# A change to a kernel

A Trainium2 kernel in raw Bass. Each change is traced through the code before it is run; then its result is given, and at the end why.

## The inputs

From the reference program:

~~~python
kernel_name = 'mk_prb_d4_jaxref_r8_6cdce6'
~~~

The reference program's inputs, by name, type and shape:

~~~text
L0_attn_x: float32 [2, 512, 256]
L0_attn_q_kernel: float32 [256, 256]
L0_attn_k_kernel: float32 [256, 64]
L0_attn_v_kernel: float32 [256, 64]
L0_attn_out_kernel: float32 [256, 256]
L0_ffn_router_w: float32 [256, 8]
L0_ffn_w1: float32 [8, 256, 512]
L0_ffn_v1: float32 [8, 256, 512]
L0_ffn_w2: float32 [8, 512, 256]
L1_attn_wq: float32 [256, 256]
L1_attn_bq: float32 [256]
L1_attn_wk: float32 [256, 256]
L1_attn_bk: float32 [256]
L1_attn_wv: float32 [256, 256]
L1_attn_bv: float32 [256]
L1_attn_wo: float32 [256, 256]
L1_attn_bo: float32 [256]
L1_ffn_SU_ug: float32 [256]
L1_ffn_SU_dp: float32 [1024]
L1_ffn_Wscale_ug: float32 [2048]
L1_ffn_Wscale_dp: float32 [256]
L1_ffn_W_up: float32 [1024, 256]
L1_ffn_W_gate: float32 [1024, 256]
L1_ffn_W_down: float32 [256, 1024]
L2_attn_Wq: float32 [256, 256]
L2_attn_bq: float32 [256]
L2_attn_Wk: float32 [256, 256]
L2_attn_bk: float32 [256]
L2_attn_Wv: float32 [256, 256]
L2_attn_bv: float32 [256]
L2_attn_Wo: float32 [256, 256]
L2_attn_bo: float32 [256]
L2_ffn_Wg: float32 [8, 256]
L2_ffn_W1: float32 [8, 128, 256]
L2_ffn_W2: float32 [8, 256, 128]
L2_ffn_W3: float32 [8, 128, 256]
L2_ffn_bias: float32 [8]
L3_attn_W_qkvz: float32 [256, 12288]
L3_attn_W_ba: float32 [256, 64]
L3_attn_conv_kernel: float32 [4, 1, 8192]
L3_attn_A_log: float32 [32]
L3_attn_dt_bias: float32 [32]
L3_attn_norm_weight: float32 [128]
L3_attn_W_out: float32 [4096, 256]
L3_ffn_lut: float32 [16]
L3_ffn_gate_idx: int32 [688, 256]
L3_ffn_up_idx: int32 [688, 256]
L3_ffn_down_idx: int32 [256, 688]
~~~

## The kernel

This version passes the check below. Parts that the changes do not touch are left out, as marked.

~~~python
from contextlib import ExitStack
import numpy as np
import concourse.bass as bass
from concourse import mybir
F32 = mybir.dt.float32
I32 = mybir.dt.int32
U32 = mybir.dt.uint32
ALU = mybir.AluOpType
ACT = mybir.ActivationFunctionType
AX = mybir.AxisListType
P = 128
B, T, C = 2, 512, 256
# ... lines 13 to 15 left out
NH, HD = 16, 16
HP = 32
HG = P // HP
NG = NH // HG
BANK = 512
class Stage:
    stale = []
    def __init__(self, nc, name):
        self.nc, self.name, self.ctx, self.sem_ctx, self.sems = nc, name, ExitStack(), ExitStack(), []
# ... lines 25 to 37 left out
    def buf(self, name, shape, dtype=F32):
        return self.ctx.enter_context(self.nc.sbuf_tensor(f"{self.name}_{name}", shape, dtype))
    def sem(self, name):
        self.sems.append(self.sem_ctx.enter_context(self.nc.semaphore(f"{self.name}_{name}")))
        return self.sems[-1]
def layer_norm(nc, name, ps, x, xn, mean_of, ident, ahead=None):
    with Stage(nc, name) as s:
# ... lines 45 to 52 left out
        with nc.Block() as block:
# ... lines 54 to 100 left out
            def _(act):
# ... lines 102 to 108 left out
                for b in range(B):
                    of = slice(b * ST, (b + 1) * ST)
                    act.wait_ge(var_ready, b + 1)
                    act.activation(rstd[:, of], ps[:, B + b, of], ACT.Sqrt,
                                   bias=eps[:, 0:1]).then_inc(std_ready, 1)
# ... lines 114 to 118 left out
    def __init__(self, s, d, weights, first, entries, buf=None):
        self.weights, self.first, self.d = weights, first, d
        buf = buf or s.buf
# ... lines 122 to 149 left out
        self.sums = nc.dram_tensor(name + "_sums", (self.places + (SLOT_TILES if apart else 1) * P, C), F32).ap()
        self.wr = s.buf("wr", [P, KC, E_ALL])
        self.bias = s.buf("expert_bias", [P, E_ALL])
# ... lines 153 to 163 left out
        self.over, self.tiles = s.buf("over", [P, E_ALL, E_ALL]), s.buf("tiles", [P, E_ALL])
# ... lines 165 to 169 left out
        self.row = s.buf("row", [P, TOP, TT, ROW])
# ... lines 171 to 234 left out
        of = ps[:, bank, :].rearrange("p (t c) -> p t c", c=C)
# ... lines 236 to 336 left out
def rope_and_experts(nc, whole, ps, d, x, xn, ident, looked_up):
    with Stage(nc, "a0") as s:
# ... lines 339 to 341 left out
        XS = 4
        E_ROW = 2 * KC * FF + FT * C
        arena = -(-nc.sbuf_base // 64) * 64
        def at(name, shape, kb, dtype=F32):
# ... lines 346 to 412 left out
        with nc.Block() as block:
# ... lines 414 to 457 left out
            def _(pe):
# ... lines 459 to 541 left out
                def gate(i, e):
                    pe.wait_ge(xt_ready, i + 1)
                    if i < E_ALL:
                        pe.wait_ge(w_loaded[i], 3 * 16)
                    if i >= 2:
                        pe.wait_ge(silu_ready, i - 1)
                    up(i, e, 0, H1, h_psum)
# ... lines 549 to 646 left out
            def _(act):
                def take_std(r):
# ... lines 649 to 651 left out
                    act.activation(rstd[:, r, :], ps[:, RMS_BANK[r], 0:ST], ACT.Sqrt, bias=eps[:, 0:1],
                                   scale=1.0 / C).then_inc(std_ready, 1)
# ... lines 654 to 667 left out
                for n in range(HG * GROUPS):
# ... lines 669 to 671 left out
                    act.activation(probs[:, n % PROBS, :], ps[:, score_bank[n], :], ACT.Exp,
                                   scale=HD ** -0.5).then_inc(probs_ready, 1)
# ... lines 674 to 690 left out
                def take_y(i):
# ... lines 692 to 694 left out
                    act.activation(y[:, i % 2, :], ps[:, Y + i % 2, 0:C], ACT.Copy,
                                   scale=xs[:, i % XS, C:C + 1]).then_inc(y_ready, 1)
# ... lines 697 to 707 left out
            def _(pool):
# ... lines 709 to 717 left out
                def turn_by_cos(t):
# ... lines 719 to 722 left out
                    pool.tensor_tensor(by_cos[:, t % 2, :], qk[:, b * NG + g, kind, :],
                                       turned[:, 0, t // NG, :], ALU.mult).then_inc(cos_done, 1)
# ... lines 725 to 745 left out
            def _(dve):
# ... lines 747 to 763 left out
                def turn_tables(r):
# ... lines 765 to 767 left out
                    for c in range(2):
                        dve.tensor_tensor(turned[:, c, r, :], rope[:, c, :], ps[:, RMS_BANK[r], :],
                                          ALU.mult).then_inc(turned_ready, 1)
                def turn_by_sin(t):
# ... lines 772 to 776 left out
                    dve.tensor_tensor(by_sin[:, t % 2, :], ps[:, SWAP_BANK + t % 2, :],
                                      turned[:, 1, t // NG, :], ALU.mult).then_inc(sin_done, 1)
# ... lines 779 to 794 left out
                def weigh_heads(i):
# ... lines 796 to 798 left out
                    dve.tensor_tensor(heads[:, i, :], mixed[:, i % 2, :], recip[:, i % 2, :],
                                      ALU.mult).then_inc(heads_ready, 1)
# ... lines 801 to 804 left out
                def gate(i):
                    dve.wait_ge(up_psum, i + 1)
                    dve.wait_ge(silu_ready, i + 1)
                    if i >= 2:
                        dve.wait_ge(gt_psum, i - 1)
                    dve.tensor_tensor(gated[:, i % 2, :], act_h[:, i % 2, :], ps[:, H3 + i % 2, :],
                                      ALU.mult).then_inc(gated_ready, 1)
# ... lines 812 to 832 left out
def alibi_attention(nc, ps, d, x, xn, norm, then):
    with Stage(nc, "a1") as s:
# ... lines 835 to 885 left out
        with nc.Block() as block:
# ... lines 887 to 1022 left out
            def _(act):
                def take_q(i):
                    act.wait_ge(q_psum, i + 1)
                    act.activation(q_all[:, i, :], ps[:, Q_BANK, :], ACT.Identity,
                                   bias=side[:, i % NG:i % NG + 1]).then_inc(q_ready, 1)
                def take_k(i):
                    act.wait_ge(k_psum, i + 1)
                    act.activation(k_all[:, i, :], ps[:, K_BANK, :], ACT.Identity,
                                   bias=bk[:, i % NG:i % NG + 1]).then_inc(k_taken, 1)
                def take_top(i):
# ... lines 1033 to 1035 left out
                    act.activation(top_rows[:, i % 2, :], ps[:, Q_BANK, :], ACT.Copy).then_inc(top_taken, 1)
                def take_v(t):
# ... lines 1038 to 1040 left out
                    act.activation(values[:, 2 * t:2 * t + 2, :, 0:HD],
                                   ps[:, K_BANK, :].rearrange("p (t h e) -> p t h e", t=2, h=NH),
                                   ACT.Copy).then_inc(v_taken, 1)
# ... lines 1044 to 1055 left out
                def copy_mixed(i):
# ... lines 1057 to 1059 left out
                    act.activation(mixed[:, i % 2, :], ps[:, Q_BANK + i % 2, :], ACT.Copy).then_inc(mixed_ready, 1)
                for n in range(ALL_UNITS):
# ... lines 1062 to 1065 left out
                    act.activation(probs[:, n % RING, :, 0:(ST - kt) * P], ps[:, banks(ALL_UNITS + n), 0:(ST - kt) * P],
                                   ACT.Exp, scale=HD ** -0.5).then_inc(probs_ready, 1)
# ... lines 1068 to 1071 left out
            def _(pool):
# ... lines 1073 to 1098 left out
                for i in range(NI):
                    pool.wait_ge(mixed_ready, i + 1)
                    pool.wait_ge(recip_ready, ST * (i + 1))
                    pool.tensor_tensor(heads[:, i, :], mixed[:, i % 2, :], recip[:, i % 2, :],
                                       ALU.mult).then_inc(heads_ready, 1)
# ... lines 1104 to 1148 left out
def linear_and_experts(nc, whole, ps, d, x, xn, ident, norm):
    with Stage(nc, "a2") as s:
        w = s.buf("w", [P, 3, KC, C])
        wo, bias, bo = s.buf("wo", [P, KC, C]), s.buf("bias", [P, 3, KC]), s.buf("bo", [P, KC])
# ... lines 1153 to 1156 left out
        def load(sp):
            route.load_first(sp)
            sp.dma_start(w[:, :, :, :], d["a2_w"].rearrange("q (k p) n -> p q k n", p=P)).then_inc(loaded, 16)
            sp.dma_start(bias[:, :, :], d["a2_bias"]).then_inc(loaded, 16)
# ... lines 1161 to 1194 left out
        with nc.Block() as block:
# ... lines 1196 to 1312 left out
            def _(act):
# ... lines 1314 to 1318 left out
                for t in range(NT):
# ... lines 1320 to 1322 left out
                    if kind == 2:
                        act.activation(val[:, m * B + b, :], at, ACT.Identity,
                                       bias=bias[:, kind, m:m + 1]).then_inc(val_ready, 1)
                        continue
                    act.activation(expo[:, n, :], at, ACT.Exp, bias=bias[:, kind, m:m + 1]).then_inc(exp_ready, 1)
                    act.activation(relu[:, n, :], at, ACT.Relu, bias=bias[:, kind, m:m + 1]).then_inc(relu_ready, 1)
                    n += 1
                def take_x(i):
# ... lines 1331 to 1333 left out
                    act.activation(xt[:, i % DEEP, :, :].rearrange("p k t -> p (k t)"), ps[:, XT[i % 2], 0:C],
                                   ACT.Copy).then_inc(xt_ready, 1)
# ... lines 1336 to 1340 left out
                def take_y(i):
# ... lines 1342 to 1344 left out
                    act.activation(y[:, i % YS, :], ps[:, Y[i % 2], 0:C], ACT.Copy,
                                   scale=xs[:, i, C:C + 1]).then_inc(y_ready, 1)
# ... lines 1347 to 1365 left out
            def _(dve):
# ... lines 1367 to 1378 left out
                for n in range(KC * B):
                    dve.wait_ge(phi_ready, n + 1)
                    dve.wait_ge(val_ready, n + 1)
                    dve.tensor_tensor(val[:, n, :], expo[:, n, :], val[:, n, :], ALU.mult).then_inc(kv_ready, 1)
                for n in range(KC * B):
                    dve.wait_ge(kv_ready, n + 1)
                    dve.tensor_tensor_scan(total[:, n, :], ones[:, :], val[:, n, :], 0.0,
                                           ALU.mult, ALU.add).then_inc(total_ready, 1)
                for n in range(KC * B):
                    phi(KC * B + n)
                for b in range(B):
                    for m in range(KC):
# ... lines 1391 to 1393 left out
                        dve.scalar_tensor_tensor(total[:, n, :], expo[:, KC * B + n, :], HD ** -0.5,
                                                 total[:, n, :], ALU.mult, ALU.mult).then_inc(ctx_ready, 1)
# ... lines 1396 to 1401 left out
                def gate(i):
                    dve.wait_ge(silu_ready, i + 1)
                    if i >= DEEP:
                        dve.wait_ge(gt_psum, i - DEEP + 1)
                    dve.tensor_tensor(gated[:, i % DEEP, :], act_h[:, i % 2, :], ps[:, H[i % 2], FF:2 * FF],
                                      ALU.mult).then_inc(gated_ready, 1)
# ... lines 1408 to 1434 left out
        self.gate, self.up = s.buf("w_gate", [P, KC, self.INTER]), s.buf("w_up", [P, KC, self.INTER])
# ... lines 1436 to 1444 left out
        for to, of in ((self.su_ug, "f1_su_ug"), (self.had, "hadamard"), (self.su_dp, "f1_su_dp"),
                       (self.sc_up, "f1_sc_up"), (self.sc_gate, "f1_sc_gate"), (self.sc_dp, "f1_sc_dp")):
            sp.dma_start(to[:, :], d[of]).then_inc(self.small, 16)
        sp.dma_start(self.raw[:, :, :], d["f1_w_down"].rearrange("(f p) n -> p f n", p=P)).then_inc(self.down_loaded, 16)
        for to, of in ((self.gate, "f1_w_gate"), (self.up, "f1_w_up")):
# ... lines 1450 to 1452 left out
        for n, (of, to) in enumerate(((self.raw, self.mid), (self.mid, self.raw), (self.raw, self.mid))):
# ... lines 1454 to 1460 left out
def hadamard_layer(nc, s, ps, d, x, xn, looked_up, weights):
# ... lines 1462 to 1478 left out
    with nc.Block() as block:
# ... lines 1480 to 1520 left out
        def _(act):
            for q in range(4):
                act.wait_ge(w_psum, q + 1)
                act.activation(w_down[:, 2 * q:2 * q + 2, :].rearrange("p f n -> p (f n)"), ps[:, 4 + q, :],
                               ACT.Copy, scale=1.0 / 32).then_inc(w_ready, 1)
            for n in range(KC * B):
                act.wait_ge(xh_psum, n + 1)
                act.activation(xh[:, n // B, n % B * T:(n % B + 1) * T], ps[:, n, :], ACT.Copy,
                               scale=1.0 / 16).then_inc(xh_ready, 1)
            act.wait_ge(small, 6 * 16)
            for t in range(TILES):
                act.wait_ge(up_ready, t + 1)
                act.activation(act_h[:, t % 2, :], ps[:, t % 2, :], ACT.Silu,
                               scale=sc_gate[:, t // B:t // B + 1]).then_inc(silu_ready, 1)
        @block.vector
        def _(dve):
            dve.wait_ge(small, 6 * 16)
            dve.tensor_tensor(sc_both[:, :], sc_up[:, :], su_dp[:, :], ALU.mult).then_inc(both_ready, 1)
            for k in range(KC):
                dve.tensor_scalar(signed[:, k, :], xn[:, k, :], su_ug[:, k:k + 1], None,
                                  ALU.mult).then_inc(signed_ready, 1)
# ... lines 1542 to 1546 left out
            for t in range(TILES):
# ... lines 1548 to 1551 left out
                dve.scalar_tensor_tensor(gated[:, t % 4, :], ps[:, 2 + t % 2, :], sc_both[:, f:f + 1],
                                         act_h[:, t % 2, :], ALU.mult, ALU.mult).then_inc(gated_ready, 1)
                for n in (2 * t, 2 * t + 1):
                    look.unit(dve, n, n, LUT // 2 + n // 4)
            for b in range(B):
                dve.wait_ge(down_done, TILES - B + b + 1)
                for m in range(KC):
                    part = x[:, m, b * T:(b + 1) * T]
                    dve.scalar_tensor_tensor(part, ps[:, 4 + b * KC + m, :], sc_dp[:, m:m + 1], part,
                                             ALU.mult, ALU.add).then_inc(added, 1)
KH, VPK = 16, 2
VH = KH * VPK
TAPS = 4
CH = T // P
PR = B * VPK
def delta_and_looked_up(nc, ps, d, x, xn, norm, looked_up):
    K_G, K_NBETA, K_BETA, K_NEG, K_LEFT, K_END, K_GC = range(7)
# ... lines 1569 to 1571 left out
    F_TILES = WF * B
    W = CH * KH
    SB = 16
# ... lines 1575 to 1580 stand in the diff
    g_dram = nc.dram_tensor("a3_g_dram", (TT * VH, P), F32).ap()
    with Stage(nc, "a3") as s:
        w_ba, dt_bias, a_log = s.buf("w_ba", [P, KC, 2 * VH]), s.buf("dt_bias", [P, VH]), s.buf("a_log", [P, VH])
# ... lines 1584 to 1592 left out
        w_qkv, w_z = s.buf("w_qkv", [P, KC, 4 * P]), s.buf("w_z", [P, KC, VPK * P])
        w_out = s.buf("w_out", [P, VPK, C])
# ... lines 1595 to 1620 left out
        zs = s.buf("zs", [P, 2, TT, VPK * P])
        low, decay, grown = (s.buf(n, [P, PR, P]) for n in ("low", "decay", "grown"))
        gc_turned, gc_rows = s.buf("gc_turned", [P, 2, P]), s.buf("gc_rows", [P, 2, PR, P])
        v0, v0_off = s.buf("v0", [P, 3, PR, P]), s.buf("v0_off", [P, 3, PR, HP])
# ... lines 1625 to 1631 stand in the diff
        xf, sq, xnorm, out_t = (s.buf(n, [P, PR, P]) for n in ("xf", "sq", "xnorm", "out_t"))
        sums, var, rstd = s.buf("sums", [P, PR]), s.buf("var", [P, PR]), s.buf("rstd", [P, PR])
        act_h = [of[:, :, :].rearrange("p r t -> p (r t)") for of in (sq, out_t)]
# ... lines 1635 to 1638 left out
        def sems(*names):
            return [s.sem(n) for n in names]
        (filled,) = sems("filled")
        (filled_raw, cleared) = sems("filled_raw", "cleared")
        (ba_ready, g_act, g_step, sums_ready, gates_ready) = sems(
            "ba_ready", "g_act", "g_step", "sums_ready", "gates_ready")
        (proj_ready, raw_ready, conv_step, conv_ready, qkv_ready, z_ready, zs_ready) = sems(
            "proj_ready", "raw_ready", "conv_step", "conv_ready", "qkv_ready", "z_ready", "zs_ready")
        (kq_ready, vrow_psum, krow_psum, low_ready, decay_ready, grown_ready) = sems(
            "kq_ready", "vrow_psum", "krow_psum", "low_ready", "decay_ready", "grown_ready")
        (gc_psum, gc_turned_ready, gc_stored) = sems("gc_psum", "gc_turned_ready", "gc_stored")
        gc_loaded = sems("gc_loaded0", "gc_loaded1")
        (at_ready, v0_ready, qg_ready, vrow_ready, krow_ready) = sems(
            "at_ready", "v0_ready", "qg_ready", "vrow_ready", "krow_ready")
        (v0_stored, off_loaded, l_loaded, sub_step, sub_done, t_stored, t_loaded, widened) = sems(
            "v0_stored", "off_loaded", "l_loaded", "sub_step", "sub_done", "t_stored", "t_loaded", "widened")
        (wa_psum, wa_ready, a_psum, za_ready, tb_ready, wb_psum, wb_ready, b_psum) = sems(
            "wa_psum", "wa_ready", "a_psum", "za_ready", "tb_ready", "wb_psum", "wb_ready", "b_psum")
        (zh_ready, th_ready, wc_psum, wc_ready, c_psum, inv_ready) = sems(
            "zh_ready", "th_ready", "wc_psum", "wc_ready", "c_psum", "inv_ready")
        (ks_psum, rest_ready, x_psum, vnew_ready, o_psum, ds_psum, state_ready) = sems(
            "ks_psum", "rest_ready", "x_psum", "vnew_ready", "o_psum", "ds_psum", "state_ready")
# ... lines 1661 to 1666 stand in the diff
        SMALL = 13
        BG, BK, BT, BO, BW, BZ, BH, BR = range(8)
        PROJ = (BW, BZ, BH)
# ... lines 1670 to 1676 left out
        def bank(n):
            return ps[:, n, :].rearrange("p (r t) -> p r t", r=PR)
        def narrow(n):
            return ps[:, n, 0:PR * HP].rearrange("p (r t) -> p r t", r=PR)
        def upper(n):
            return ps[:, n, PR * P // 2:].rearrange("p (r t) -> p r t", r=PR)
        def lower(n):
            return ps[:, n, 0:PR * P // 2].rearrange("p (r t) -> p r t", r=PR)
        def gate(kind, w, r):
            tt, vh = r // VPK * CH + w % CH, w // CH * VPK + r % VPK
            return gates[:, kind * TT + tt, vh:vh + 1]
# ... lines 1688 to 1706 left out
        with nc.Block() as block:
            @block.sync
            def _(sp):
                def load_gates(w):
# ... lines 1711 to 1715 left out
                    sp.dma_start(gc_rows[:, w % 2, :, :].rearrange("p (b v) t -> p b v t", b=B),
                                 rows.partition_broadcast(P)).then_inc(gc_loaded[w % 2], 16)
                def spread(w):
                    sp.wait_ge(v0_ready, PR * (w + 1))
                    sp.dma_start(v_dram[w % 2, 0:P * PR * P].rearrange("(p r c) -> p r c", p=P, r=PR),
                                 v0[:, w % 3, :, :]).then_inc(v0_stored, 16)
                    if w >= 1:
                        sp.wait_ge(off_loaded, 64 * w)
                    for k in range(4):
                        of = slice(k * HP, k * HP + SB)
                        sp.dma_start(v0_off[of, w % 3, :, SB:],
                                     v0[of, w % 3, :, k * HP + SB:(k + 1) * HP]).then_inc(off_loaded, 16)
# ... lines 1728 to 1782 left out
            def _(pe):
# ... lines 1784 to 1801 left out
                def part(w, n):
# ... lines 1803 to 1805 left out
                    if n % 2 == 0:
                        at = bg_parts.index(parts[n])
                        if at:
# ... lines 1809 to 1814 stand in the diff
                    g, t = parts[n]
                    if t < 8:
                        project(g, t, (BG, BK)[n % 2])
                    else:
                        project_z(g, t - 8, (BG, BK)[n % 2])
                def make_scores(w):
                    before = parts_of(w - 3)
                    if before:
# ... lines 1823 to 1828 stand in the diff
                    for b in range(B):
                        mm = pe.matmul(bank(BK)[:, 2 * b:2 * b + 2, :], chunk(w, 1, b),
                                       qkv[:, w // CH % 2, 0:2, b, w % CH * P:(w % CH + 1) * P],
                                       start=True, stop=True)
                    mm.then_inc(kq_ready, 1)
                def turn_values(w):
# ... lines 1835 to 1838 left out
                    for r in range(PR):
                        mm = pe.transpose(bank(BT)[:, r, :], chunk(w, 2 + r % VPK, r // VPK), ident[:, :])
# ... lines 1841 to 1846 left out
                def join_a(w):
# ... lines 1848 to 1851 left out
                    for r in range(PR):
                        for q in Q4:
                            mm = pe.matmul(narrow(BW)[q, r, :], v0_off[q, w % 3, r, :], t_wide[q, 1, r, :],
                                           start=True, stop=True)
                    mm.then_inc(wa_psum, 1)
                def close_a(w):
                    pe.wait_ge(wa_ready, w + 1)
# ... lines 1859 to 1864 stand in the diff
                    for r in range(PR):
                        for k in range(3):
                            q, at_col = Q4[k], Q4[k % 2]
                            mm = pe.matmul(lower(BH)[q, r, at_col], t_wide[q, 0, r, :], wa[q, r, :],
                                           start=True, stop=True)
                    mm.then_inc(a_psum, 1)
                def join_b(w):
                    pe.wait_ge(tb_ready, w + 1)
                    for r in range(PR):
                        for k in (0, 2):
                            mm = pe.matmul(narrow(BW)[Q4[k + 1], r, :], v0[Q4[k], w % 3, r, Q4[k + 1]],
                                           tb[Q4[k], r, :], start=True, stop=True)
                    mm.then_inc(wb_psum, 1)
                def close_b(w):
                    pe.wait_ge(wb_ready, w + 1)
                    pe.wait_ge(za_ready, w + 1)
                    for r in range(PR):
                        for k in (0, 2):
                            pe.matmul(bank(BZ)[Q4[k], r, Q4[k + 1]], wb[Q4[k + 1], r, :], za[Q4[k + 1], r, :],
                                      start=True, stop=True)
                        mm = pe.matmul(lower(BH)[Q4[1], r, Q4[0]], za[Q4[1], r, :], wb[Q4[1], r, :],
                                       start=True, stop=True)
# ... lines 1887 to 1902 stand in the diff
                        pe.wait_ge(ot_ready, w - 1)
                    if w % CH == 0:
                        return
                    pe.wait_ge(state_ready, PR * grown_before(w))
                    for b in range(B):
                        mm = pe.matmul(bank(BR)[:, VPK * b:VPK * (b + 1), :], chunk(w, 1, b),
                                       state[:, VPK * b:VPK * (b + 1), :], start=True, stop=True)
                    mm.then_inc(ks_psum, 1)
                def solve(w):
                    if w % CH == 0:
                        pe.wait_ge(vrow_ready, w + 1)
                    else:
                        pe.wait_ge(rest_ready, PR * grown_before(w))
                    pe.wait_ge(inv_ready, w + 1)
                    for r in range(PR):
                        right = v_row[:, w % 4, r, :] if w % CH == 0 else rest[:, r, :]
                        mm = pe.matmul(bank(BR)[:, r, :], inv[:, w % 2, r, :], right, start=True, stop=True)
                    mm.then_inc(x_psum, 1)
# ... lines 1921 to 1953 left out
                def project_out(w):
# ... lines 1955 to 1961 left out
                    for m in range(KC):
                        for v in range(VPK):
                            mm = pe.matmul(bank(BO)[:, B * m:B * (m + 1), :], w_out[:, v, m * P:(m + 1) * P],
                                           out_t[:, v::VPK, :], start=v == 0, stop=v == VPK - 1)
# ... lines 1966 to 2096 left out
            def _(act):
                def copy_raw(g, t, of):
# ... lines 2099 to 2102 left out
                    act.activation(raw[:, mt, b, TAPS - 1:], ps[:, of, :], ACT.Copy).then_inc(raw_ready, 1)
# ... lines 2104 to 2111 left out
                def part(w, n):
                    parts = parts_of(w)
                    if n < len(parts):
                        g, t = parts[n]
                        if t < 8:
# ... lines 2117 to 2122 stand in the diff
                def grow(w):
                    act.wait_ge(gc_loaded[w % 2], 16 * (w // 2 + 1))
                    if w >= 1:
                        act.wait_ge(qg_ready, w)
                    act.activation(grown[:, :, :], gc_rows[:, w % 2, :, :], ACT.Exp).then_inc(grown_ready, 1)
                def make_values(w):
                    act.wait_ge(vrow_psum, w + 1)
                    act.activation(v_row[:, w % 4, :, :], bank(BT), ACT.Copy).then_inc(vrow_ready, 1)
                def make_keys(w):
                    act.wait_ge(krow_psum, w + 1)
                    for r in range(PR):
                        act.activation(k_row[:, w % 4, r, :], bank(BT)[:, r // VPK, :], ACT.Copy,
                                       scale=gate(K_LEFT, w, r)).then_inc(krow_ready, 1)
                def copy_tb(w):
                    act.wait_ge(a_psum, w + 1)
                    act.activation(tb[0:3 * HP, :, :], lower(BH)[0:3 * HP, :, 0:HP], ACT.Copy).then_inc(tb_ready, 1)
                def copy_wb(w):
                    act.wait_ge(wb_psum, w + 1)
# ... lines 2141 to 2150 stand in the diff
                def new_values(w):
                    act.wait_ge(x_psum, w + 1)
                    for r in range(PR):
                        act.activation(v_new[:, r, :], bank(BR)[:, r, :], ACT.Copy,
                                       scale=gate(K_BETA, w, r)).then_inc(vnew_ready, 1)
# ... lines 2156 to 2162 left out
                def copy_out(w):
# ... lines 2164 to 2166 left out
                    act.activation(out_t[:, :, :], bank(BR), ACT.Copy, scale=nw[:, 0:1]).then_inc(ot_ready, 1)
# ... lines 2168 to 2173 left out
                act.activation(a_log[:, :], a_log[:, :], ACT.Exp).then_inc(g_act, 1)
# ... lines 2175 to 2177 left out
                act.activation(z_b[:, :, :], z_b[:, :, :], ACT.Exp, scale=-1.0).then_inc(g_act, 1)
                act.wait_ge(g_act, 3)
                act.activation(z_b[:, :, :], z_b[:, :, :], ACT.Ln, bias=1.0).then_inc(g_act, 1)
# ... lines 2181 to 2183 left out
                for kind, n in ((K_LEFT, 5), (K_NEG, 6), (K_END, 7)):
                    act.activation(gates[:, kind * TT:(kind + 1) * TT, :],
                                   gates[:, kind * TT:(kind + 1) * TT, :], ACT.Exp).then_inc(g_act, 1)
# ... lines 2187 to 2190 left out
                for t in range(5, 8):
                    copy_raw(0, t, PROJ[t % 3])
# ... lines 2193 to 2198 stand in the diff
                silu(0, 2)
                f_silu(2)
                silu(0, 3)
                make_values(0)
                for n in range(3):
# ... lines 2204 to 2209 stand in the diff
                make_values(1)
                for n in range(3):
# ... lines 2212 to 2216 left out
                for t in range(WF, F_TILES):
                    f_silu(t)
# ... lines 2219 to 2224 stand in the diff
                        new_values(w - 1)
                    part(w, 0)
# ... lines 2227 to 2232 left out
                    if made(w):
                        copy_wb(w)
# ... lines 2235 to 2240 stand in the diff
                        square(w - 1)
                    if silus:
# ... lines 2243 to 2246 left out
                        silu(w // CH + 1, 2)
                    part(w, 2)
                    if silus:
                        silu(w // CH + 1, 3)
                    if made(w):
                        copy_whole(w)
                    part(w, 3)
                    if made(w + 2):
                        make_keys(w + 2)
            @block.gpsimd
            def _(pool):
# ... lines 2258 to 2265 left out
                def normed(w):
# ... lines 2267 to 2269 left out
                    pool.tensor_tensor(xnorm[:, :, :], xf[:, :, :],
                                       rstd[:, :].unsqueeze(2).broadcast_to([P, PR, P]), ALU.mult
                                       ).then_inc(xnorm_ready, 1)
                def substitute(w):
# ... lines 2274 to 2282 left out
                    for j in range(1, SB - 1):
                        n = SB - 1 - j
                        pool.wait_ge(sub_step, steps * w + 2 * j)
                        pool.tensor_tensor(term[:, 0:j, j + 1:], z[:, 0:j, j:j + 1].broadcast_to([HP, j, n]),
                                           rows[:, j:j + 1, j + 1:].broadcast_to([HP, j, n]),
                                           ALU.mult).then_inc(sub_step, 1)
# ... lines 2289 to 2301 left out
            def _(dve):
                def convolve(g, i, j):
# ... lines 2304 to 2306 left out
                    if j == 0:
# ... lines 2308 to 2310 left out
                        dve.tensor_scalar(to, rows, tap, None, ALU.mult).then_inc(conv_step, 1)
                        return
                    dve.wait_ge(conv_step, 12 * g + 3 * i + j)
                    dve.scalar_tensor_tensor(to, rows, tap, to, ALU.mult,
# ... lines 2315 to 2320 left out
                def make_low(w):
                    dve.wait_ge(gc_loaded[w % 2], 16 * (w // 2 + 1))
                    if w >= 1:
                        dve.wait_ge(decay_ready, w)
                    for r in range(PR):
                        dve.scalar_tensor_tensor(low[:, r, :], gc_rows[:, w % 2, r, :], gate(K_GC, w, r), floor[:, :],
                                                 ALU.subtract, ALU.min).then_inc(low_ready, 1)
                def make_at(w):
                    dve.wait_ge(kq_ready, w + 1)
                    dve.wait_ge(decay_ready, w + 1)
                    dve.tensor_tensor(
                        at[:, w % 4, :, :].rearrange("p (b v) t -> p b v t", b=B),
                        bank(BK)[:, 0::2, :].unsqueeze(2).broadcast_to([P, B, VPK, P]),
                        decay[:, :, :].rearrange("p (b v) t -> p b v t", b=B), ALU.mult).then_inc(at_ready, 1)
                def make_v0(w):
                    dve.wait_ge(kq_ready, w + 1)
                    dve.wait_ge(decay_ready, w + 1)
# ... lines 2338 to 2343 stand in the diff
                        qg[:, w % 4, :, :].rearrange("p (b v) t -> p b v t", b=B),
                        qkv[:, w // CH % 2, 0, :, w % CH * P:(w % CH + 1) * P].unsqueeze(2).broadcast_to(
                            [P, B, VPK, P]),
                        grown[:, :, :].rearrange("p (b v) t -> p b v t", b=B), ALU.mult).then_inc(qg_ready, 1)
                def widen(w):
                    dve.wait_ge(t_loaded, 16 * (w + 1))
                    dve.tensor_tensor(t_wide[:, :, :, :].rearrange("p k r (h c) -> p (k r) h c", h=2),
                                      t_narrow[:, :, :, :].rearrange("p k r c -> p (k r) c").unsqueeze(2).broadcast_to(
                                          [P, 2 * PR, 2, SB]),
                                      side[:, :, :].unsqueeze(1).broadcast_to([P, 2 * PR, 2, SB]),
                                      ALU.mult).then_inc(widened, 1)
                def close_wa(w):
                    dve.wait_ge(wa_psum, w + 1)
                    dve.tensor_tensor(wa[:, :, :], narrow(BW), ident32[:, :].unsqueeze(1).broadcast_to([P, PR, HP]),
                                      ALU.add).then_inc(wa_ready, 1)
                def copy_za(w):
                    dve.wait_ge(a_psum, w + 1)
                    for k in (1, 3):
                        cp = dve.tensor_copy(za[Q4[k], :, :], bank(BZ)[Q4[k], :, Q4[k]])
                    cp.then_inc(za_ready, 1)
                def copy_z_half(w):
                    dve.wait_ge(b_psum, w + 1)
                    dve.tensor_copy(z_half[SECOND, :, :], bank(BZ)[SECOND, :, SECOND]).then_inc(zh_ready, 1)
                def make_right(w):
                    if w % CH == 0:
                        return
                    dve.wait_ge(ks_psum, grown_before(w))
                    dve.wait_ge(vrow_ready, w + 1)
                    for r in range(PR):
                        dve.scalar_tensor_tensor(rest[:, r, :], bank(BR)[:, r, :], gate(K_NEG, w, r),
                                                 v_row[:, w % 4, r, :], ALU.mult, ALU.add).then_inc(rest_ready, 1)
                def gated(w):
# ... lines 2376 to 2381 left out
                    dve.scalar_tensor_tensor(xf[:, :, :].rearrange("p (b v) t -> p b (v t)", b=B),
                                             bank(BO).rearrange("p (b v) t -> p b (v t)", b=B), float(P) ** -0.5,
                                             zs[:, w // CH % 2, w % CH::CH, :], ALU.mult, ALU.mult).then_inc(xf_ready, 1)
                def carry(w):
# ... lines 2386 to 2391 left out
                    for r in range(PR):
                        dve.scalar_tensor_tensor(state[:, r, :], state[:, r, :], gate(K_END, w, r),
                                                 bank(BR)[:, r, :], ALU.mult, ALU.add).then_inc(state_ready, 1)
                def reduce(w):
# ... lines 2396 to 2398 left out
                    dve.tensor_scalar(var[:, :], sums[:, :], 1.0 / P, 1e-6, ALU.mult, ALU.add).then_inc(var_ready, 1)
# ... lines 2400 to 2405 left out
                def f_mul(t):
# ... lines 2407 to 2411 left out
                    dve.tensor_tensor(f_gated[t % 4][0:rows, :], act_h[t % 2][0:rows, :],
                                      ps[0:rows, f_bank(t, 1), :], ALU.mult).then_inc(gated_ready, 1)
# ... lines 2414 to 2417 left out
                        dve.tensor_tensor(to, to, ps[:, F_OUT[m], :], ALU.add).then_inc(f_added, 1)
                def kind(k):
                    return gates[:, k * TT:(k + 1) * TT, :]
                dve.memset(raw[:, :, :, 0:TAPS - 1], 0.0).then_inc(filled_raw, 1)
                dve.memset(v0_off[:, :, :, :], 0.0).then_inc(filled_raw, 1)
                dve.wait_ge(filled_raw, 2)
                dve.wait_ge(small, SMALL * 16)
                dve.wait_ge(ba_ready, 1)
                ba = ps[:, 0, :].rearrange("p (t n) -> p t n", t=TT)
                dve.tensor_tensor(z_a[:, :, :], ba[:, :, VH:], dt_bias[:, :].unsqueeze(1).broadcast_to([P, TT, VH]),
                                  ALU.add).then_inc(g_step, 1)
                dve.wait_ge(g_act, 1)
                dve.tensor_scalar(a_log[:, :], a_log[:, :], -1.0, None, ALU.mult).then_inc(g_step, 1)
# ... lines 2431 to 2434 left out
                dve.tensor_tensor(kind(K_G), z_b[:, :, :], a_log[:, :].unsqueeze(1).broadcast_to([P, TT, VH]),
                                  ALU.mult).then_inc(g_step, 1)
# ... lines 2437 to 2441 left out
                dve.tensor_copy(kind(K_GC), gc).then_inc(g_step, 1)
# ... lines 2443 to 2445 left out
                dve.tensor_tensor(kind(K_LEFT), total, kind(K_GC), ALU.subtract).then_inc(g_step, 1)
# ... lines 2447 to 2454 left out
                dve.tensor_scalar(kind(K_NBETA), kind(K_BETA), -1.0, None, ALU.mult).then_inc(g_step, 1)
                dve.wait_ge(g_step, 7)
                dve.tensor_scalar(kind(K_NEG), kind(K_NEG), -1.0, None, ALU.mult).then_inc(gates_ready, 1)
                dve.wait_ge(gates_ready, 1)
                f_mul(0)
                make_low(0)
# ... lines 2461 to 2466 stand in the diff
                    convolve(0, 3, j)
                f_mul(2)
                make_qg(0)
                make_low(1)
                conv(-2, 0)
                f_mul(3)
# ... lines 2473 to 2478 stand in the diff
                conv(-1, 0)
                f_mul(5)
# ... lines 2481 to 2486 left out
                for n in (BZ, BH):
                    dve.memset(ps[:, n, :], 0.0).then_inc(cleared, 1)
                f_add(1)
                for w in range(W + 2):
# ... lines 2491 to 2495 left out
                    if made(w + 2):
                        make_v0(w + 2)
# ... lines 2498 to 2503 stand in the diff
                    if made(w + 2):
                        make_qg(w + 2)
# ... lines 2506 to 2537 left out
def _constants():
# ... lines 2539 to 2541 left out
    inv = (f(1.0) / (f(10000.0) ** frac)).astype(f)
    ang = np.arange(T, dtype=f)[:, None] * inv[None, :]
# ... lines 2544 to 2638 left out
        ps = s.ctx.enter_context(nc.psum_tensor("ps", [P, 8, BANK], F32))
# ... lines 2640 to 2673 left out
~~~

## The check

Each version is built for the chip and then run in the instruction-level simulator with its race detector on. The run must end, and the outputs must be finite and agree with the reference within bounds. A version can fail by a data race, a semaphore race, a deadlock, NaN or inf, wrong values, a read of memory that it has not written, or a refusal by the build. The simulator fills memory that was never written with NaN and refuses most reads of bytes that still belong to an earlier tile.

## Change 1, to the kernel above

~~~diff
--- before.py
+++ after.py
@@ -1575,6 +1575,7 @@
     NB = P // SB
     Q4 = [slice(k * HP, (k + 1) * HP) for k in range(4)]
     FIRST, SECOND = slice(0, P // 2), slice(P // 2, P)
+    NEAR, FAR = VPK, PR - VPK
     PITCH = SB * PR * P + SB
     v_dram = nc.dram_tensor("a3_v_dram", (2, NB * PITCH), F32).ap()
     t_dram = nc.dram_tensor("a3_t_dram", (2, P, 2, PR, SB), F32).ap()
@@ -1625,7 +1626,9 @@
         l16, z16, term = s.buf("l16", [HP, 2, SB * SB]), s.buf("z16", [HP, 2, 2, SB * SB]), s.buf("term", [HP, SB, SB])
         t_narrow, t_wide = s.buf("t_narrow", [P, 2, PR, SB]), s.buf("t_wide", [P, 2, PR, HP])
         wa, wb, za, tb = (s.buf(n, [P, PR, HP]) for n in ("wa", "wb", "za", "tb"))
-        wc, z_half, t_half = (s.buf(n, [P, PR, P // 2]) for n in ("wc", "z_half", "t_half"))
+        z_half, t_half = (s.buf(n, [P, PR, P // 2]) for n in ("z_half", "t_half"))
+        wc = s.buf("wc", [P, NEAR, P // 2])
+        decay_far, v_far = s.buf("decay_far", [P, FAR, P // 2]), s.buf("v_far", [P, 3, FAR, P // 2])
         inv = s.buf("inv", [P, 2, PR, P])
         at, qg, v_row, k_row = (s.buf(n, [P, 4, PR, P]) for n in ("at", "qg", "v_row", "k_row"))
         state, rest, v_new = (s.buf(n, [P, PR, P]) for n in ("state", "rest", "v_new"))
@@ -1661,6 +1664,7 @@
         (xf_ready, sq_ready, var_ready, rstd_ready, xnorm_ready, ot_psum, ot_ready, y_psum, added) = sems(
             "xf_ready", "sq_ready", "var_ready", "rstd_ready", "xnorm_ready", "ot_psum",
             "ot_ready", "y_psum", "added")
+        (decay_far_ready, far_ready, t_far_ready) = sems("decay_far_ready", "far_ready", "t_far_ready")
         (stored,) = sems("stored")
         (up_ready, silu_ready, gated_ready, down_done, f_added) = sems(
             "f_up_ready", "f_silu_ready", "f_gated_ready", "f_down_done", "f_added")
@@ -1809,6 +1813,7 @@
                             wait_part(pe, bg_parts[at - 1])
                     elif n == 1:
                         pe.wait_ge(v0_ready, PR * (w + 3))
+                        pe.wait_ge(far_ready, w + 3)
                         pe.wait_ge(at_ready, w + 3)
                     else:
                         wait_part(pe, parts[n - 2])
@@ -1823,6 +1828,7 @@
                         wait_part(pe, before[len(before) // 2 * 2 - 1])
                     elif w >= 1:
                         pe.wait_ge(v0_ready, PR * w)
+                        pe.wait_ge(far_ready, w)
                         pe.wait_ge(at_ready, w)
                     if w % CH == 0:
                         pe.wait_ge(qkv_ready, 4 * (w // CH) + 4 if w else 2)
@@ -1859,6 +1865,7 @@
                     if w >= 1:
                         pe.wait_ge(inv_ready, w)
                         pe.wait_ge(th_ready, w)
+                        pe.wait_ge(t_far_ready, FAR * w)
                     for r in range(PR):
                         for q in Q4:
                             pe.matmul(bank(BZ)[q, r, q], wa[q, r, :], t_wide[q, 0, r, :], start=True, stop=True)
@@ -1887,16 +1894,22 @@
                     mm.then_inc(b_psum, 1)
                 def join_c(w):
                     pe.wait_ge(th_ready, w + 1)
-                    for r in range(PR):
-                        mm = pe.matmul(upper(BW)[SECOND, r, :], v0[FIRST, w % 3, r, SECOND], t_half[FIRST, r, :],
-                                       start=True, stop=True)
+                    pe.wait_ge(zh_ready, w + 1)
+                    pe.wait_ge(far_ready, w + 1)
+                    for r in range(NEAR):
+                        pe.matmul(upper(BW)[SECOND, r, :], v0[FIRST, w % 3, r, SECOND], t_half[FIRST, r, :],
+                                  start=True, stop=True)
+                        mm = pe.matmul(upper(BW)[FIRST, r, :], v_far[SECOND, w % 3, r, :],
+                                       z_half[SECOND, NEAR + r, :], start=True, stop=True)
                     mm.then_inc(wc_psum, 1)
                 def close_c(w):
                     pe.wait_ge(wc_ready, w + 1)
-                    pe.wait_ge(zh_ready, w + 1)
-                    for r in range(PR):
-                        mm = pe.matmul(bank(BZ)[FIRST, r, SECOND], wc[SECOND, r, :], z_half[SECOND, r, :],
-                                       start=True, stop=True)
+                    pe.wait_ge(t_far_ready, FAR * (w + 1))
+                    for r in range(NEAR):
+                        pe.matmul(bank(BZ)[FIRST, r, SECOND], wc[SECOND, r, :], z_half[SECOND, r, :],
+                                  start=True, stop=True)
+                        mm = pe.matmul(bank(BZ)[FIRST, NEAR + r, SECOND], t_half[FIRST, NEAR + r, :],
+                                       wc[FIRST, r, :], start=True, stop=True)
                     mm.then_inc(c_psum, 1)
                 def recall(w):
                     if w >= 2:
@@ -2117,6 +2130,13 @@
                             copy_raw(g, t, (BG, BK)[n % 2])
                         else:
                             silu_z(g, t - 8, (BG, BK)[n % 2])
+                def make_decay_far(w):
+                    act.wait_ge(gc_loaded[w % 2], 16 * (w // 2 + 1))
+                    if w >= 1:
+                        act.wait_ge(far_ready, w)
+                    for r in range(FAR):
+                        act.activation(decay_far[SECOND, r, :], gc_rows[SECOND, w % 2, NEAR + r, FIRST], ACT.Exp,
+                                       bias=gate(K_GC, w, NEAR + r)[SECOND, :], scale=-1.0).then_inc(decay_far_ready, 1)
                 def make_decay(w):
                     act.wait_ge(low_ready, PR * (w + 1))
                     act.activation(decay[:, :, :], low[:, :, :], ACT.Exp).then_inc(decay_ready, 1)
@@ -2141,10 +2161,15 @@
                     act.activation(wb[:, :, :], narrow(BW), ACT.Copy).then_inc(wb_ready, 1)
                 def copy_half(w):
                     act.wait_ge(b_psum, w + 1)
-                    act.activation(t_half[FIRST, :, :], lower(BH)[FIRST, :, :], ACT.Copy).then_inc(th_ready, 1)
+                    act.activation(t_half[FIRST, 0:NEAR, :], lower(BH)[FIRST, 0:NEAR, :],
+                                   ACT.Copy).then_inc(th_ready, 1)
+                def copy_far(w):
+                    for r in range(NEAR, PR):
+                        act.activation(t_half[FIRST, r, :], lower(BH)[FIRST, r, :], ACT.Copy,
+                                       scale=gate(K_NBETA, w, r)[FIRST, :]).then_inc(t_far_ready, 1)
                 def copy_wc(w):
                     act.wait_ge(wc_psum, w + 1)
-                    act.activation(wc[SECOND, :, :], upper(BW)[SECOND, :, :], ACT.Copy).then_inc(wc_ready, 1)
+                    act.activation(wc[:, :, :], upper(BW)[:, 0:NEAR, :], ACT.Copy).then_inc(wc_ready, 1)
                 def copy_whole(w):
                     act.wait_ge(c_psum, w + 1)
                     act.activation(inv[:, w % 2, :, :], bank(BZ), ACT.Copy).then_inc(inv_ready, 1)
@@ -2193,6 +2218,7 @@
                 silu(0, 1)
                 f_silu(0)
                 act.wait_ge(gates_ready, 1)
+                make_decay_far(0)
                 make_decay(0)
                 grow(0)
                 f_silu(1)
@@ -2204,6 +2230,7 @@
                     part(-2, n)
                 make_keys(0)
                 f_silu(3)
+                make_decay_far(1)
                 make_decay(1)
                 grow(1)
                 f_silu(4)
@@ -2219,6 +2246,7 @@
                 for w in range(W + 2):
                     silus = parts_of(w) if w % CH == 1 else []
                     if made(w + 2):
+                        make_decay_far(w + 2)
                         make_decay(w + 2)
                         grow(w + 2)
                     if made(w - 1):
@@ -2235,6 +2263,7 @@
                     part(w, 1)
                     if made(w):
                         copy_half(w)
+                        copy_far(w)
                     if made(w - 2):
                         copy_out(w - 2)
                     if made(w - 1):
@@ -2338,6 +2367,12 @@
                     for r in range(PR):
                         dve.scalar_tensor_tensor(v0[:, w % 3, r, :], bank(BK)[:, 2 * (r // VPK) + 1, :], gate(K_NBETA, w, r),
                                                  decay[:, r, :], ALU.mult, ALU.mult).then_inc(v0_ready, 1)
+                def make_far(w):
+                    dve.wait_ge(kq_ready, w + 1)
+                    dve.wait_ge(decay_far_ready, FAR * (w + 1))
+                    dve.tensor_tensor(v_far[SECOND, w % 3, :, :],
+                                      bank(BK)[SECOND, 3, FIRST].unsqueeze(1).broadcast_to([P // 2, FAR, P // 2]),
+                                      decay_far[SECOND, :, :], ALU.mult).then_inc(far_ready, 1)
                 def make_qg(w):
                     dve.wait_ge(grown_ready, w + 1)
                     dve.tensor_tensor(
@@ -2461,6 +2496,7 @@
                 for j in range(TAPS):
                     convolve(0, 2, j)
                 make_v0(0)
+                make_far(0)
                 f_mul(1)
                 make_at(0)
                 for j in range(TAPS):
@@ -2473,6 +2509,7 @@
                 for j in range(1, TAPS):
                     conv(-2, j)
                 make_v0(1)
+                make_far(1)
                 f_mul(4)
                 make_at(1)
                 make_qg(1)
@@ -2498,6 +2535,7 @@
                     if made(w):
                         widen(w)
                     if made(w + 2):
+                        make_far(w + 2)
                         make_at(w + 2)
                     if made(w):
                         close_wa(w)
~~~

### Trace

1. The hunks, in diff order.
- Constants NEAR=2, FAR=2.
- `wc` shrinks to [P,2,64]. `decay_far` [P,2,64] and `v_far` [P,3,2,64] are new.
- Three semaphores are new: decay_far_ready, far_ready, t_far_ready.
- PE `part` (n==1) and `make_scores` gain far_ready waits. `close_a` gains t_far_ready.
- `join_c` and `close_c` are rewritten: r=0,1 as before, r=2,3 through v_far, z_half and a scaled t_half, into BW and BZ.
- ACT gains `make_decay_far` and `copy_far`. `copy_half` is narrowed to r 0..1, and `copy_wc` reads BW on all partitions.
- DVE gains `make_far`, reading BK slot 3.
- Calls are added in the preludes and the main loops.

2. Is the algebra of the far half right? `make_v0` gives V[j,t] = nbeta_j * kk[j,t] * exp(gc_t - gc_j). The old path formed wc = V12^T Z11^T, then Z12 = wc^T Z22 = Z11 V12 Z22. In the far path, `make_decay_far` has partition t in 64..127 and column j in 0..63: exp(-gc_j + gc_t). `v_far[t,j]` = kk[t,j] * exp(gc_t - gc_j). The matmul `v_far[SECOND].T @ z_half[SECOND, 2+r]` yields, on partition j, sum over t of V12[j,t]/nbeta_j * Z22[t,:]. `copy_far` scales t_half[j,i] = Z11[i,j] by nbeta_j, since its partition is j. Then `t_half.T @ wc` = Z11 diag(nbeta) (V12/nbeta) Z22. The factor occurs exactly once and the sign is kept.

3. Are the indices right? r=2,3 have r//VPK = 1, so both are batch 1, and kk lies in slot 2*1+1 = 3, which is what `bank(BK)[SECOND, 3, FIRST]` names. kk is symmetric, so reading it with t on partitions is sound. `v0_off` and the masking by `floor` do not matter, because every t in SECOND exceeds every j in FIRST. The Exp argument is the same gc_t - gc_j that `make_low` forms unmasked for that block, so no new overflow appears.

4. Operand legality. `make_far` has one PSUM input and one SBUF input, both starting at partition 64, with output at 64: a single tensor input from PSUM. The ACT bias and scale pointers are [64,1] slices at the same start partition as their input. Matmul operands share their 64-row start: v_far and z_half at 64, t_half[FIRST] and wc[FIRST] at 0. Outputs start at 0 or 64.

5. Who writes each newly read byte? `copy_wc` reads upper(BW)[:,0:2,:]. SECOND is written by the near matmuls for r=0,1 and FIRST by the far ones, so every byte is fresh. t_half rows 2..3 come from `copy_far`, and z_half still holds all four r. BZ[FIRST, 0..3, SECOND] gets r=0,1 and then NEAR+r = 2,3: full coverage before `copy_whole`.

6. Waits at w=0. ACT passes gates_ready 1. K_GC and K_NBETA were written by DVE before that increment, with `dve.wait_ge(g_step, 7)` before it. `make_decay_far(0)` waits gc_loaded[0] >= 16 and raises decay_far_ready to 2. `make_far(0)` waits kq_ready 1 and decay_far_ready 2, and raises far_ready to 1. PE part(-2,1) wants far_ready >= 1, met. At w=1, ACT wants far_ready >= 1; `make_far(0)` stands ahead of `make_low(1)`, which `make_decay(1)` needed already. No cycle there.

7. The middle trip, w=5. ACT begins with `make_decay_far(7)`, wanting far_ready 7, which is `make_far(6)` of DVE trip 4. `grow(7)` just after wants qg_ready 7, from `make_qg(6)`, later in the same DVE trip. The new wait is therefore no later than an old one in the same short run. DVE `make_far(7)` wants decay_far_ready 16, which ACT gives before decay_ready 8, already demanded by `make_v0(7)`. PE part(5,1) wants far_ready 8, and `at_ready` 8 comes right behind it on DVE. The last producers, through made(w+2), are paired on ACT and DVE, so the counts agree at the end.

8. Overwrite hazards. decay_far: ACT write w waits far_ready w. gc_rows: `load_gates` has its waits in left-out lines. The new reader stands before `grow(w)` on ACT's strict FIFO, so a wait on grown_ready would cover it; that wait is unseen. v_far slot (w+2)%3 was last read by join_c(w-1). `make_far(w+2)` waits decay_far_ready, raised by ACT after `copy_whole(w-1)`, which waited c_psum w, later than join_c(w-1). That closes it. t_half and z_half rewrites wait b_psum w+1, which PE raises after close_c(w-1).

9. BH: `copy_far(w)` reads rows 2,3 after th_ready is already raised, so th_ready no longer covers them. `close_a(w+1)` has `pe.wait_ge(t_far_ready, FAR * (w + 1))` in effect. `close_c(w)` reads the scaled rows only after 2*(w+1). Both close.

10. BW between engines: join_c now writes quadrants 0,1 too. `copy_wb(w)` read them on ACT ahead of `copy_half(w)`, whose th_ready join_c waits for; `close_wa` was done before join_b's chain. BZ against `copy_z_half`: the zh_ready wait moved from close_c up to join_c, still ahead on the same queue. Could the earlier wait deadlock? `copy_z_half` needs only b_psum itself. DVE's order ahead of it lies in left-out lines, so this stays a small risk.

11. Row tiles. In join_c the near matmul uses rows 0-63 into BW quadrants 2,3 and the far one rows 64-127 into quadrants 0,1: same bank, disjoint quadrants, the kind of write join_a also makes. In close_c the near matmul has rows 64-127 and writes BZ partitions 0-63. The next has rows 0-63 and writes BZ partitions 0-63 too. These are different row tiles into one bank and the same quadrants, with no semaphore between. The Trainium skill (PSUM) says such a pair can overlap and raise PSUM_COLLISION on silicon. The bytes are disjoint (r against NEAR+r), and the skill (TensorE) states that matmuls start and end in program order. A detector that compares bytes or engines sees ordered accesses; one that models row tiles would report it.

12. Space: wc -512 B, decay_far +512 B, v_far +1536 B, net 1536 B per partition. The total cannot be formed from the printed lines. Three semaphores are a small addition.

13. Weighing. Values, counts and overwrites close on printed lines. The riskiest new access is close_c's pair of row tiles in BZ. Program order on the one PE queue and disjoint columns close it for a byte-level detector, though not on the chip. The forecast is a pass, with a bank-conflict report as the main alternative and an unseen DVE order as a lesser one.

Verdict before the run: it passes the check (chance of passing: 66 in 100).

### Result

The version failed with a data race.

~~~text
PsumBankConflict: PSUM bank conflict (core 0): PE WRITE(ps) and the earlier PE WRITE(ps) both use PSUM bank 5, partitions 0-31, and nothing orders them: the earlier instruction is PE instruction #1905 and engine PE is only synchronized with PE instructions through #1904. PSUM collision: two Tensor Engine matmuls from different row tiles (stationary operands at SBUF partitions 64 and 0, tiling mode 64x64) write the same PSUM bank quadrant (partitions 0-63 and 0-63) without ordering. The PE array runs different row tiles of one tiling mode concurrently; on trn2 this is NRT error 1004 (PSUM_COLLISION) at 4 or more fp32 columns per matmul and silently wrong sums at 1-2 columns.
Prior Instruction I-10674 :  PE Matmult wait:S[a3_t_far_ready]>=2 out=[dt.float32@ps_set+2624:[[4096, 64], [1, 64]]] in=[dt.float32@a3_z_half_set+16384:[[256, 64], [1, 64]], dt.float32@a3_wc_set+8192:[[128, 64], [1, 64]]] start_tensor_calc=True stop_tensor_calc=True tile_size=(64, 64) tile_position=(64, 0) 
Current Instruction I-10675 :  PE Matmult out=[dt.float32@ps_set+2880:[[4096, 64], [1, 64]]] in=[dt.float32@a3_wc_set:[[128, 64], [1, 64]], dt.float32@a3_t_half_set+128:[[256, 64], [1, 64]]] start_tensor_calc=True stop_tensor_calc=True tile_size=(64, 64) tile_position=(0, 0) 
~~~

## Trying a fix

Step 11 found it: in `close_c`, `wc[SECOND, r, :]` sits in row tile 64 and `t_half[FIRST, NEAR + r, :]` in row tile 0, both writing BZ (bank 5), partitions 0-63. A repair must separate them with a wait on the near matmuls' completion; queue order is insufficient.

~~~diff
--- before.py
+++ after.py
@@ -1666,4 +1666,5 @@
             "ot_ready", "y_psum", "added")
         (decay_far_ready, far_ready, t_far_ready) = sems("decay_far_ready", "far_ready", "t_far_ready")
+        (near_psum,) = sems("near_psum")
         (stored,) = sems("stored")
         (up_ready, silu_ready, gated_ready, down_done, f_added) = sems(
@@ -1907,6 +1908,9 @@
                     pe.wait_ge(t_far_ready, FAR * (w + 1))
                     for r in range(NEAR):
-                        pe.matmul(bank(BZ)[FIRST, r, SECOND], wc[SECOND, r, :], z_half[SECOND, r, :],
-                                  start=True, stop=True)
+                        mm = pe.matmul(bank(BZ)[FIRST, r, SECOND], wc[SECOND, r, :], z_half[SECOND, r, :],
+                                       start=True, stop=True)
+                    mm.then_inc(near_psum, 1)
+                    pe.wait_ge(near_psum, w + 1)
+                    for r in range(NEAR):
                         mm = pe.matmul(bank(BZ)[FIRST, NEAR + r, SECOND], t_half[FIRST, NEAR + r, :],
                                        wc[FIRST, r, :], start=True, stop=True)
~~~

The near pair shares one row tile and raises `near_psum` to w + 1 once per window; the far pair starts only after that count, so no two row tiles overlap in BZ. The increment precedes its wait on the same queue, so no cycle arises. `c_psum` still follows all four matmuls. One more semaphore is the only resource added. The remaining risk is a later fault hidden by the early stop, perhaps `load_gates` against the new reader or the values. Chance of passing: 85 in 100.

The patched version passed the check.

The pass confirms that waiting on `near_psum` before the far matmuls orders the two row tiles in BZ; the patched version was not run on a chip. This cures the fault and keeps the far path whole. A wait was not the only possible repair, as the try has it: outputs in separate banks would also keep the two row tiles apart. It gives up any overlap between near and far matmuls inside `close_c`, and adds one semaphore. `join_c` needs no such wait, because its two row tiles write opposite partition halves.

## Why change 1 failed

The Trainium skill's PSUM page decides the case: software must synchronize different row tiles that write one bank and quadrant, and disjoint columns do not help. Before the change every matmul of `close_c` had its stationary operand in `wc[SECOND, r, :]`, one row tile.

A chip would be harmed too: each matmul writes 64 fp32 columns, and the page gives error 1004 from 4 columns up.

The trace in hindsight. Step 11 found the exact pair and the risk on silicon, then closed it: "The bytes are disjoint (r against NEAR+r)" and "matmuls start and end in program order". It noted that a detector that models row tiles would report the pair, yet the forecast rested on one that compares only bytes or engines. The PSUM page names this case separately from two-engine conflicts, and in-order starts and completions do not stop two row tiles from being in flight together.

Step 13 repeated the error, resting a pass on what it admitted does not hold "on the chip". Its claim that overwrites "close on printed lines" is also too strong, because step 8 left the wait that protects `gc_rows` in `load_gates` unseen; the patched version ran with no report there. Of the steps that a pass depended on, the algebra of step 2, the coverage of step 5 and the slot arithmetic of step 8 hold. The lesser risk of step 10, an unseen DVE order, did not show: the patched version keeps that `zh_ready` wait in `join_c` and passed.

To carry over. When a change adds a matmul beside another on partial row tiles, compare the stationary start partitions, the PSUM bank and the output quadrants: two different row tiles of one mode need separate banks, separate quadrants, or a wait or an explicit drain between them. Neither disjoint columns nor PE program order is enough.
